# A change to a kernel

A Trainium2 kernel in raw Bass. Each change is traced through the code before it is run; then its result is given, and at the end why.

## The inputs

From the reference program:

~~~python
kernel_name = 'mk_macaron_d1_jaxref_r8_fdc018'
_drawn_inputs = setup_inputs
def setup_inputs(seed: int=0):
    np.random.seed(seed)
    _w = jnp.asarray
    def _L0_attn_setup():
        import jax, jax.numpy as jnp
        import numpy as np
        D_MODEL = 256
        N_HEADS = 16
        HEAD_DIM = D_MODEL // N_HEADS
        key = jax.random.key(seed)
        ks = jax.random.split(key, 5)
        b, l, d = (2, 256, D_MODEL)
        x = jax.random.normal(ks[0], (b, l, d), dtype=jnp.float32)
        s_qkv = 1.0 / np.sqrt(d)
        W_qkv = jax.random.uniform(ks[1], (3 * d, d), dtype=jnp.float32, minval=-s_qkv, maxval=s_qkv)
        b_qkv = jax.random.uniform(ks[2], (3 * d,), dtype=jnp.float32, minval=-s_qkv, maxval=s_qkv)
        W_out = jax.random.uniform(ks[3], (d, d), dtype=jnp.float32, minval=-s_qkv, maxval=s_qkv)
        b_out = jax.random.uniform(ks[4], (d,), dtype=jnp.float32, minval=-s_qkv, maxval=s_qkv)
        return {'x': x, 'W_qkv': W_qkv, 'b_qkv': b_qkv, 'W_out': W_out, 'b_out': b_out}
    _L0_attn_in = _L0_attn_setup()
    def _L0_ffn_setup():
        import jax, jax.numpy as jnp
        import numpy as np
        HIDDEN = 256
        N_EXPERTS = 8
        N_SHARED = 2
        TOP_K = 2
        MOE_FF = 176
        SHARED_FF = N_SHARED * MOE_FF
        SCALE = 2.5
        BATCH, SEQ = (2, 128)
        key = jax.random.key(seed)
        ks = jax.random.split(key, 8)
        s = 0.02
        return {'hidden_states': jax.random.normal(ks[0], (BATCH, SEQ, HIDDEN), jnp.float32), 'gate_w': jax.random.normal(ks[1], (N_EXPERTS, HIDDEN), jnp.float32) * s, 'shared_wg': jax.random.normal(ks[2], (SHARED_FF, HIDDEN), jnp.float32) * s, 'shared_wu': jax.random.normal(ks[3], (SHARED_FF, HIDDEN), jnp.float32) * s, 'shared_wd': jax.random.normal(ks[4], (HIDDEN, SHARED_FF), jnp.float32) * s, 'exp_wg': jax.random.normal(ks[5], (N_EXPERTS, MOE_FF, HIDDEN), jnp.float32) * s, 'exp_wu': jax.random.normal(ks[6], (N_EXPERTS, MOE_FF, HIDDEN), jnp.float32) * s, 'exp_wd': jax.random.normal(ks[7], (N_EXPERTS, HIDDEN, MOE_FF), jnp.float32) * s}
    _L0_ffn_in = _L0_ffn_setup()
    _d = {'L0_attn_x': _L0_attn_in['x'], 'L0_attn_W_qkv': _L0_attn_in['W_qkv'], 'L0_attn_b_qkv': _L0_attn_in['b_qkv'], 'L0_attn_W_out': _L0_attn_in['W_out'], 'L0_attn_b_out': _L0_attn_in['b_out'], 'L0_ffn_gate_w': _L0_ffn_in['gate_w'], 'L0_ffn_shared_wg': _L0_ffn_in['shared_wg'], 'L0_ffn_shared_wu': _L0_ffn_in['shared_wu'], 'L0_ffn_shared_wd': _L0_ffn_in['shared_wd'], 'L0_ffn_exp_wg': _L0_ffn_in['exp_wg'], 'L0_ffn_exp_wu': _L0_ffn_in['exp_wu'], 'L0_ffn_exp_wd': _L0_ffn_in['exp_wd']}
    _x0 = _d['L0_attn_x']
    _d['L0_attn_x'] = jax.random.normal(jax.random.fold_in(jax.random.key(seed), 1), (4, 1024, 256), dtype=_x0.dtype)
    del _x0
    return _d
def setup_inputs(seed=0):
    import zlib
    import numpy as np
    out = dict(_drawn_inputs(seed))
    spreads = {}
    factors = {'L0_ffn_shared_wg': 2.873,
     'L0_ffn_shared_wu': 2.839,
     'L0_ffn_shared_wd': 2.84,
     'L0_ffn_gate_w': 3.099,
     'L0_ffn_exp_wg': 2.689}
    for name, (base, spread) in spreads.items():
        noise = np.random.default_rng([zlib.crc32(name.encode()), seed]).standard_normal(out[name].shape)
        drawn = base * np.exp(spread * noise) if base else spread * noise
        out[name] = jnp.asarray(drawn.astype(out[name].dtype))
    for name, factor in factors.items():
        out[name] = (out[name] * factor).astype(out[name].dtype)
    return out
~~~

## The kernel

This version passes the check below. Parts that the changes do not touch are left out, as marked.

~~~python
from contextlib import ExitStack
import concourse.bass as bass
from concourse import mybir
ALU = mybir.AluOpType
ACT = mybir.ActivationFunctionType
AX = mybir.AxisListType
F32 = mybir.dt.float32
F32R = mybir.dt.float32r
BF16 = mybir.dt.bfloat16
I32 = mybir.dt.int32
U32 = mybir.dt.uint32
ds = bass.ds
P = 128
TOP_K = 2
PARTS = 3
# ... lines 16 to 26 left out
def since(n, k):
    return not isinstance(n, int) or n >= k
def until(n, k, total):
    return not isinstance(n, int) or n + k < total
def half(n, k):
    return n // 2 if isinstance(n, int) else (n - k % 2) // 2
# ... lines 33 to 37 left out
    def sem(name):
        made.append(nc.alloc_semaphore(f"{tag}_{name}"))
        return made[-1]
    stack.callback(clear)
    return sem
class Shapes:
    def __init__(self, x, w_up, w_down, gate):
# ... lines 45 to 54 left out
        self.HD = 16
        self.HEADS = self.D // self.HD
        self.G = self.HEADS // 4
        assert self.NS == 2 and self.NC == 2 and 2 * self.FH == self.FF and P // 2 < self.FH <= P and self.NT % 4 == 0 and self.NJ % 4 == 0
def feed_forward(nc, tag, S, X, ST, MV, ident, w_up, w_down, w_shared, gate, xn_dram, y_dram, out_dram):
    D, NT, NU, NS, FF, E, NJ, FH = S.D, S.NT, S.NU, S.NS, S.FF, S.E, S.NJ, S.FH
    NG = NT * TOP_K
    with ExitStack() as ctx:
        def sb(name, shape, dt=F32):
            return ctx.enter_context(nc.sbuf_tensor(f"{tag}_{name}", shape, dt))
# ... lines 65 to 77 left out
        NW = NT // 4
        assert NW <= NU <= NW + 2
        with ExitStack() as c1:
            sem = semaphores(nc, c1, f"{tag}1")
            def sb1(name, shape, dt=F32):
                return c1.enter_context(nc.sbuf_tensor(f"{tag}1_{name}", shape, dt))
            def ps1(name, shape):
                return c1.enter_context(nc.psum_tensor(f"{tag}1_{name}", shape, F32))
# ... lines 86 to 177 left out
            def raw_target(u, b):
                return 48 * (half(u, b) + 1) - 16 * b
# ... lines 180 to 183 left out
            def _(sp):
                sp.dma_start(GW[:, :, :], gate.rearrange("(c p) e -> p c e", p=P)).then_inc(gate_in, 16)
                def load_unit(u):
                    b = u % 2
                    if u >= 2:
                        sp.wait_ge(split_w, u - 1)
                    sp.dma_start(stage[:, b, :].rearrange("p (c f) -> p c f", c=2),
                                 w_up[:, u, :].rearrange("(c p) f -> p c f", p=P)).then_inc(raw_in[b], 16)
                    for at, rows, dst in down_parts(u):
                        src = w_shared[at:at + rows, :] if u < NS else w_down[u - NS, at:at + rows, :]
                        sp.dma_start(stageD[0:rows, b, dst, :], src).then_inc(raw_in[b], 16)
# ... lines 195 to 198 left out
                for k in range(2):
                    sp.wait_ge(xn_out[k], 16 * (NW // 2))
            @block.gpsimd
            def _(pool):
# ... lines 203 to 210 left out
                for u in range(NU):
# ... lines 212 to 216 left out
                    nc.gpsimd.tensor_tensor(WUl[:, :, wu], up, WUh[:, :, wu].bitcast(F32), ALU.subtract)
                    for _, rows, slot in down_parts(u):
# ... lines 219 to 224 left out
                        last = nc.gpsimd.tensor_tensor(lo, stageD[0:rows, b, slot, :], hi.bitcast(F32), ALU.subtract)
# ... lines 226 to 236 left out
            def _(act):
                act.wait_ge(rstd_in, 1)
                nc.scalar.activation(RSTD[:, :], RSTD[:, :], ACT.Sqrt).then_inc(rstd_out, 1)
                def x_high(w, k, i):
# ... lines 241 to 243 left out
                    nc.scalar.activation(xh[:, k, :, i * P:(i + 1) * P],
                                         ps_x[i][:, 0:D].rearrange("p (c n) -> p c n", c=2),
                                         ACT.Copy).then_inc(xh_done, 1)
                def weights_high(u, b):
                    act.wait_ge(raw_in[b], raw_target(u, b))
                    nc.scalar.activation(WUh[:, :, ds(u * (2 * FF), 2 * FF)],
                                         stage[:, b, :].rearrange("p (c f) -> p c f", c=2),
                                         ACT.Copy).then_inc(weights_hi, 1)
                    shared = isinstance(u, int) and u < NS
                    for _, rows, slot in down_parts(u if shared else NS):
# ... lines 254 to 257 left out
                        nc.scalar.activation(hi, stageD[0:rows, b, slot, :], ACT.Copy).then_inc(weights_hi, 1)
                for i in range(4):
                    x_high(0, 0, i)
                for w, k in steps(act, NW, 2):
# ... lines 262 to 264 left out
                    if until(w, 1, NW):
# ... lines 266 to 270 left out
                    nc.scalar.activation(LT[:, k, :], ps_lt[k][:, :], ACT.Copy).then_inc(lt_copied, 1)
                    weights_high(w, k)
                act.wait_ge(gate_done, NW)
                nc.scalar.activation(SC[:, :, :].rearrange("p t e -> p (t e)"), ps_gate[:, :],
                                     ACT.Sigmoid).then_inc(sig_done, 1)
                weights_high(NW, NW % 2)
                act.wait_ge(pre_done, 1)
                nc.scalar.activation(PRE[:, :], ps_count[:, 0, :], ACT.Copy).then_inc(pre_copied, 1)
                nc.scalar.activation(TOT[:, :], ps_count[:, 1, :], ACT.Copy).then_inc(pre_copied, 1)
                for u in range(NW + 1, NU):
                    weights_high(u, u % 2)
                act.wait_ge(slot_parts, 1)
                for n in range(8):
# ... lines 284 to 286 left out
                    nc.scalar.activation(TSEL[:, n % 2, :, 0, :], EQT[:, n % 2, :, :], ACT.Copy,
                                         scale=par_f[:, :]).then_inc(par_ids, 1)
            @block.vector
            def _(dve):
# ... lines 291 to 298 left out
                nc.vector.tensor_tensor(ADD[:, :], ident[0:2 * E, 0:E], ident[0:2 * E, E:2 * E], ALU.add)
                link(nc.vector.tensor_copy(GWhl[:, :, 0:E], GW[:, :, :]))
                nc.vector.tensor_tensor(GWhl[:, :, E:2 * E], GW[:, :, :], GWhl[:, :, 0:E].bitcast(F32),
                                        ALU.subtract).then_inc(gate_w, 1)
# ... lines 303 to 305 left out
                nc.vector.tensor_scalar(RSTD[:, :], MV[:, :, 1], EPS, None, ALU.add).then_inc(rstd_in, 1)
                dve.wait_ge(rstd_out, 1)
                link(nc.vector.reciprocal(RSTD[:, :], RSTD[:, :]))
                def normalise(w, k, i):
                    if since(w, 2):
                        dve.wait_ge(xT_done, 4 * w + i - 7)
                        if i == 0:
                            dve.wait_ge(xn_out[k], 16 * half(w, k))
                    t = 4 * w + i
                    nc.vector.tensor_scalar(XN[:, k, i, :], X2[:, ds(t * D, D)], MV2[:, ds(2 * t, 1)],
                                            RSTD[:, ds(t, 1)], ALU.subtract, ALU.mult).then_inc(xn_ready, 1)
                def x_low(w, k, i):
                    dve.wait_ge(xh_done, 4 * w + i + 1)
                    nc.vector.tensor_tensor(xl[:, k, :, i * P:(i + 1) * P],
                                            ps_x[i][:, 0:D].rearrange("p (c n) -> p c n", c=2),
                                            xh[:, k, :, i * P:(i + 1) * P].bitcast(F32),
                                            ALU.subtract).then_inc(xl_done, 1)
                for i in range(4):
                    normalise(0, 0, i)
                for w, k in steps(dve, NW, 2):
                    for i in range(4):
                        if until(w, 1, NW):
# ... lines 328 to 339 left out
                for k in range(TOP_K):
# ... lines 341 to 348 left out
                    if k == 0:
                        link(nc.vector.scalar_tensor_tensor(SC2[:, :, :], OH[:, 0, :, :], -4.0, SC[:, :, :],
                                                            ALU.mult, ALU.add))
                        src = SC2
                nc.vector.tensor_tensor(SEL[:, :, :].rearrange("p e t -> p t e"), OH[:, 0, :, :],
                                        OH[:, 1, :, :], ALU.add).then_inc(sel_done, 1)
                link(nc.vector.tensor_tensor(DEN[:, :], M12[:, 0, :], M12[:, 1, :], ALU.add))
                link(nc.vector.tensor_scalar(DEN[:, :], DEN[:, :], 1e-20, None, ALU.add))
# ... lines 357 to 364 left out
                link(nc.vector.tensor_tensor_scan(CUMf, ones_f[:, :], TOT[:, :], 0.0, ALU.mult, ALU.add))
                link(nc.vector.tensor_tensor(EXCf, CUMf, TOT[:, :], ALU.subtract))
                link(nc.vector.tensor_tensor(CNT[:, :], CUM[:, :, NT - 1], EXC[:, :, 0], ALU.subtract))
                link(nc.vector.tensor_scalar(CNTi[:, :], CNT[:, :], float(P - 1), None, ALU.add))
# ... lines 369 to 371 left out
                link(nc.vector.tensor_tensor_scan(CT[:, :], ones_f[:, 0:E], NTI[:, :], 0.0, ALU.mult, ALU.add))
                link(nc.vector.tensor_tensor(BASE[:, :], CT[:, :], NTI[:, :], ALU.subtract))
                link(nc.vector.scalar_tensor_tensor(BASE[:, :], BASE[:, :], float(P), EXC[:, :, 0],
                                                    ALU.mult, ALU.subtract))
                link(nc.vector.tensor_tensor(SLOTf, EXCf, PRE[:, :], ALU.add))
                link(nc.vector.tensor_tensor(SLOT[:, :, :], SLOT[:, :, :],
                                             BASE[:, :].unsqueeze(2).to_broadcast([P, E, NT]), ALU.add))
                for k in range(TOP_K):
                    link(nc.vector.tensor_tensor(EQ[:, :, :], OH[:, k, :, :],
                                                 SLOT[:, :, :].rearrange("p e t -> p t e"), ALU.mult))
                    link(nc.vector.tensor_reduce(SL[:, k, :], EQ[:, :, :], AX.X, ALU.add))
# ... lines 383 to 393 left out
                link(nc.vector.tensor_reduce(UF[:, :], GE[:, :, :], AX.X, ALU.add))
                link(nc.vector.tensor_scalar(unit_i[:, :], UF[:, :], float(E - 1), float(NS), ALU.min, ALU.add))
# ... lines 396 to 409 left out
                link(nc.vector.scalar_tensor_tensor(tok_u[:, :], tokf[:, NJ:2 * NJ], float(P), tokf[:, 0:NJ],
                                                    ALU.mult, ALU.add))
            @block.tensor
            def _(pe):
# ... lines 414 to 437 left out
                for w, k in steps(pe, NW, 2):
                    if until(w, 1, NW):
# ... lines 440 to 444 left out
                turn_logits(NW - 1, 1)
# ... lines 446 to 463 left out
def expert_stage(nc, tag, S, ident, WUh, WUl, WDh, WDl, tok_u, unit_i, xn_dram, y_dram):
    D, FF, NU, NS, NJ, FH = S.D, S.FF, S.NU, S.NS, S.NJ, S.FH
    with ExitStack() as c2:
        def sb(name, shape, dt=F32):
            return c2.enter_context(nc.sbuf_tensor(f"{tag}2_{name}", shape, dt))
        def ps(name):
            return [c2.enter_context(nc.psum_tensor(f"{tag}2_{name}{i}", [P, 512], F32)) for i in range(2)]
        sem = semaphores(nc, c2, f"{tag}2")
# ... lines 472 to 502 left out
        def _(sp):
            for j, k in steps(sp, NJ, 4):
                sp.wait_ge(y_copied, j + 1)
                sp.dma_start(y_dram[ds(j * P, P), :], YS[:, k, :]).then_inc(y_out[k], 16)
            for k in range(4):
                sp.wait_ge(y_out[k], 16 * (NJ // 4))
        @block.scalar
        def _(act):
            def y_copy(j, k):
# ... lines 512 to 514 left out
                nc.scalar.activation(YS[:, k, :], ps_y[k % 2][:, 0:D], ACT.Copy).then_inc(y_copied, 1)
            def x_high(j, k):
# ... lines 517 to 519 left out
                nc.scalar.activation(xs[0][:, k % 2, :], ps_x[k % 2][:, 0:D], ACT.Copy).then_inc(xh_done, 1)
            def h_high(j, k):
# ... lines 522 to 524 left out
                nc.scalar.activation(hs[0][:, k % 2, :], ps_h[k % 2][0:FH, 0:2 * P], ACT.Copy).then_inc(hh_done, 1)
# ... lines 526 to 541 left out
        def _(dve):
            def x_low(j, k):
                dve.wait_ge(xh_done, j + 1)
                nc.vector.tensor_tensor(xs[1][:, k % 2, :], ps_x[k % 2][:, 0:D],
                                        xs[0][:, k % 2, :].bitcast(F32), ALU.subtract).then_inc(xl_done, 1)
            def h_low(j, k):
                dve.wait_ge(hh_done, j + 1)
                nc.vector.tensor_tensor(hs[1][:, k % 2, :], ps_h[k % 2][0:FH, 0:2 * P],
                                        hs[0][:, k % 2, :].bitcast(F32), ALU.subtract).then_inc(hl_done, 1)
# ... lines 551 to 624 left out
def shared_stage(nc, tag, S, X, ST, MV, RSTD, W12, slots_u, ident, WUh, WUl, WSh, WSl, y_dram, out_dram):
# ... lines 626 to 628 left out
    with ExitStack() as c3:
        def sb(name, shape, dt=F32):
            return c3.enter_context(nc.sbuf_tensor(f"{tag}3_{name}", shape, dt))
        def ps(name):
            return [c3.enter_context(nc.psum_tensor(f"{tag}3_{name}{i}", [P, 512], F32)) for i in range(2)]
        sem = semaphores(nc, c3, f"{tag}3")
# ... lines 635 to 675 left out
        def _(sp):
            if out_dram is not None:
                for t, k in steps(sp, NT, 4):
                    sp.wait_ge(x_done, t + 1)
                    sp.dma_start(out_dram[ds(t * P, P), :], X2[:, ds(t * D, D)]).then_inc(stored, 16)
                sp.wait_ge(stored, 16 * NT)
        @block.scalar
        def _(act):
            def x_high(t, k):
# ... lines 685 to 687 left out
                nc.scalar.activation(xs[0][:, k % 2, :], ps_x[k % 2][:, 0:D], ACT.Copy).then_inc(xh_done, 1)
            def h_high(t, k):
# ... lines 690 to 692 left out
                nc.scalar.activation(hs[0][:, k % 2, :], ps_h[k % 2][:, 0:HC * P], ACT.Copy).then_inc(hh_done, 1)
# ... lines 694 to 706 left out
        def _(dve):
            nc.vector.memset(H[:, :, HF:HC * P], 0.0).then_inc(zeroed, 1)
            def normalise(t, k):
                if since(t, 4):
                    dve.wait_ge(xT_done, t - 3)
                nc.vector.tensor_scalar(XN[:, k, :], X2[:, ds(t * D, D)], MV2[:, ds(2 * t, 1)],
                                        RSTD[:, ds(t, 1)], ALU.subtract, ALU.mult).then_inc(xn_ready, 1)
            def x_low(t, k):
                dve.wait_ge(xh_done, t + 1)
                nc.vector.tensor_tensor(xs[1][:, k % 2, :], ps_x[k % 2][:, 0:D],
                                        xs[0][:, k % 2, :].bitcast(F32), ALU.subtract).then_inc(xl_done, 1)
            def h_low(t, k):
                dve.wait_ge(hh_done, t + 1)
                nc.vector.tensor_tensor(hs[1][:, k % 2, :], ps_h[k % 2][:, 0:HC * P],
                                        hs[0][:, k % 2, :].bitcast(F32), ALU.subtract).then_inc(hl_done, 1)
            def add_expert(t, k, c):
# ... lines 723 to 727 left out
                nc.vector.scalar_tensor_tensor(x_t, YG[:, k, c, :], W2[:, ds(t + c * NT, 1)], x_t,
                                               ALU.mult, ALU.add).then_inc(mixed, 1)
            def add_shared(t, k):
# ... lines 731 to 733 left out
                nc.vector.scalar_tensor_tensor(x_t, ps_y[k % 2][:, 0:D], HALF, x_t,
                                               ALU.mult, ALU.add).then_inc(x_done, 1)
# ... lines 736 to 789 left out
                    last = nc.tensor.matmul(ps_u[s][:, 0:2 * FF], xs[a][:, k % 2, c * P:(c + 1) * P],
                                            W_up[b][:, c, s * 2 * FF:(s + 1) * 2 * FF],
                                            start=i == 0, stop=i == len(plan) - 1)
                last.then_inc(up_done, 1)
            def transpose_h(t, k):
                pe.wait_ge(h_ready, 2 * t + 2)
                for c in range(HC):
                    last = nc.tensor.transpose(ps_h[k % 2][:, c * P:(c + 1) * P], H[:, k % 2, c * P:(c + 1) * P],
                                               ident[:, :])
                last.then_inc(hT_done, 1)
            def down(t, k):
                if since(t, 2):
                    pe.wait_ge(x_done, t - 1)
                pe.wait_ge(hl_done, t + 1)
                plan = split_passes(HC)
                for i, (c, a, b) in enumerate(plan):
                    rows = min(P, HF - c * P)
                    last = nc.tensor.matmul(ps_y[k % 2][:, 0:D], hs[a][0:rows, k % 2, c * P:(c + 1) * P],
                                            W_down[b][0:rows, c, :], start=i == 0, stop=i == len(plan) - 1)
                last.then_inc(y_done, 1)
            transpose_x(0, 0)
            pe.wait_ge(zeroed, 1)
            for t, k in steps(pe, NT, 4):
                up(t, k, 0)
                if until(t, 1, NT):
                    transpose_x(t + 1, (k + 1) % 4)
                if since(t, 1):
                    transpose_h(t - 1, (k - 1) % 4)
                up(t, k, 1)
                if since(t, 2):
                    down(t - 2, (k - 2) % 4)
            transpose_h(NT - 1, 3)
            down(NT - 2, 2)
            down(NT - 1, 3)
def attention(nc, S, X, ST, MV, ident, w_qkv, b_qk, b_v, w_out, b_out):
    with ExitStack() as ctx:
        V = ctx.enter_context(nc.sbuf_tensor("V", [P, S.NT, S.HEADS, S.HD + 1], F32))
        qk_dram = nc.dram_tensor("qk_scratch", (S.B, S.G, PARTS, P, S.L), BF16, kind="Internal").ap()
        x_dram = nc.dram_tensor("x_scratch", (S.T, S.D), F32, kind="Internal").ap()
        QO = [ctx.enter_context(nc.sbuf_tensor(f"QO{i}", [P, S.HEADS // S.G, S.L], BF16)) for i in range(4)]
        KO = [ctx.enter_context(nc.sbuf_tensor(f"KO{i}", [P, S.HEADS // S.G, S.L], BF16)) for i in range(4)]
        project_stage(nc, S, X, ST, MV, ident, w_qkv, b_qk, b_v, V, QO, KO, qk_dram, x_dram)
# ... lines 832 to 838 stand in the diff
    operand, src, at = (QO, q, 0) if n % 2 == 0 else (KO, kk, GF)
    eng.dma_start(operand[g % 4][part * HD:(part + 1) * HD, :, :].rearrange("e (h c) l -> e h c l", h=2),
                  qk_dram[g // S.G, g % S.G, src, at:at + GF, :]
                  .rearrange("(h e c) l -> e h c l", h=2, c=2)).then_inc(done, 16)
def project_stage(nc, S, X, ST, MV, ident, w_qkv, b_qk, b_v, V, QO, KO, qk_dram, x_dram):
    D, NT, HD, HEADS, G, L = S.D, S.NT, S.HD, S.HEADS, S.G, S.L
    GF = D // G
    W = 4 * P
    assert G == 4
    NW = S.T // W
    with ExitStack() as c:
        def sb(name, shape, dt=F32):
            return c.enter_context(nc.sbuf_tensor(f"p_{name}", shape, dt))
        def ps(name, n=2):
            return [c.enter_context(nc.psum_tensor(f"p_{name}{i}", [P, 512], F32)) for i in range(n)]
        sem = semaphores(nc, c, "p")
        WR = sb("WR", [P, 2, 3 * D])
        Wh = sb("Wh", [P, 2, 3 * D], F32R)
        Wl = sb("Wl", [P, 2, 3 * D], F32R)
        BQK = sb("BQK", [P, G])
        BV = sb("BV", [P, D])
# ... lines 860 to 866 stand in the diff
        MV2 = MV[:, :, :].rearrange("p t s -> p (t s)")
        V2 = V[:, :, :, :].rearrange("p t h e -> p (t h e)")
        weights_in = sem("weights_in")
        weights_hi = sem("weights_hi")
        weights = sem("weights")
        ones = sem("ones")
        chain = sem("chain")
        rstd_in = sem("rstd_in")
        rstd_out = sem("rstd_out")
        xn_ready = sem("xn_ready")
        xT_done = sem("xT_done")
        xh_done = sem("xh_done")
        xl_done = sem("xl_done")
        qk_done = sem("qk_done")
        part1_done = sem("part1_done")
        rest_done = sem("rest_done")
        part2_done = sem("part2_done")
# ... lines 884 to 890 stand in the diff
        @block.sync
        def _(sp):
            sp.dma_start(WR[:, :, :], w_qkv.rearrange("(c p) f -> p c f", p=P)).then_inc(weights_in, 16)
            sp.dma_start(BQK[:, :], b_qk).then_inc(weights_in, 16)
# ... lines 895 to 928 stand in the diff
            act.wait_ge(rstd_in, 1)
            nc.scalar.activation(RSTD[:, :], RSTD[:, :], ACT.Sqrt).then_inc(rstd_out, 1)
            act.wait_ge(weights_in, 48)
            for c in (1, 0):
                nc.scalar.activation(Wh[:, c, :], WR[:, c, :], ACT.Copy).then_inc(weights_hi, 1)
            def x_high(w, k, i):
                act.wait_ge(xT_done, 4 * w + i + 1)
                if i == 0 and since(w, 2):
                    act.wait_ge(v_done, 4 * w - 4)
# ... lines 938 to 946 stand in the diff
                for g in range(G):
# ... lines 948 to 960 stand in the diff
            def link(ins):
                count[0] += 1
                ins.then_inc(chain, 1)
                dve.wait_ge(chain, count[0])
            for t in range(NT):
                last = nc.vector.bn_aggr(MV[:, t, :], ST[:, t, :])
            link(last)
            nc.vector.tensor_scalar(RSTD[:, :], MV[:, :, 1], EPS, None, ALU.add).then_inc(rstd_in, 1)
            dve.wait_ge(rstd_out, 1)
            link(nc.vector.reciprocal(RSTD[:, :], RSTD[:, :]))
            dve.wait_ge(weights_in, 48)
            dve.wait_ge(ones, 1)
            def normalise(w, i):
                if since(w, 1):
                    dve.wait_ge(xT_done, 4 * w + i - 3)
                t = 4 * w + i
                nc.vector.tensor_scalar(XN[:, i, :], X2[:, ds(t * D, D)], MV2[:, ds(2 * t, 1)],
                                        RSTD[:, ds(t, 1)], ALU.subtract, ALU.mult).then_inc(xn_ready, 1)
            def x_low(w, k, i):
                dve.wait_ge(xh_done, 4 * w + i + 1)
                nc.vector.tensor_tensor(xs[1][:, k, :, i * P:(i + 1) * P],
                                        ps_x[i % 2][:, 0:D].rearrange("p (c n) -> p c n", c=2),
                                        xs[0][:, k, :, i * P:(i + 1) * P].bitcast(F32),
                                        ALU.subtract).then_inc(xl_done, 1)
            for i in range(4):
                normalise(0, i)
            dve.wait_ge(weights_hi, 2)
            nc.vector.tensor_tensor(Wl[:, 0, :], WR[:, 0, :], Wh[:, 0, :].bitcast(F32),
                                    ALU.subtract).then_inc(weights, 1)
            for i in range(4):
                x_low(0, 0, i)
            normalise(1, 0)
            for w, k in steps(dve, NW, 2):
                for g in range(G):
                    if g + 1 < G and until(w, 1, NW):
                        normalise(w + 1, g + 1)
                    if g + 1 == G and until(w, 2, NW):
                        normalise(w + 2, 0)
                    if until(w, 1, NW):
                        x_low(w + 1, 1 - k, g)
                    dve.wait_ge(part1_done, G * w + g + 1)
# ... lines 1002 to 1008 stand in the diff
                        V2[:, ds(t * (HEADS * (HD + 1)), HEADS * (HD + 1))]
                        .rearrange("p (h e) -> p h e", h=HEADS)[:, :, 0:HD],
                        ps_v[g % 2][:, 0:D].rearrange("p (h e) -> p h e", h=HEADS),
                        BV[:, :].rearrange("p (h e) -> p h e", h=HEADS), ALU.add).then_inc(v_copied, 1)
        @block.tensor
        def _(pe):
            Ws = (Wh, Wl)
            def transpose_x(w, i):
                pe.wait_ge(xn_ready, 4 * w + i + 1)
                if i >= 2 or since(w, 1):
                    pe.wait_ge(xl_done, 4 * w + i - 1)
                for c in range(2):
                    last = nc.tensor.transpose(ps_x[i % 2][:, c * P:(c + 1) * P],
                                               XN[:, i, c * P:(c + 1) * P], ident[:, :])
                last.then_inc(xT_done, 1)
            for i in range(4):
                transpose_x(0, i)
            pe.wait_ge(weights, 2)
            for w, k in steps(pe, NW, 2):
                pe.wait_ge(xl_done, 4 * w + 4)
                for g in range(G):
                    if until(w, 1, NW):
                        transpose_x(w + 1, g)
                    if g >= 2 or since(w, 1):
                        pe.wait_ge(rest_done, G * w + g - 1)
                    for i, (c, a, b) in enumerate(split_passes(2)):
                        wt = Ws[a][:, c, 2 * g * GF:2 * (g + 1) * GF]
                        last = nc.tensor.matmul(ps_qk[g % 2][:, :], wt, xs[b][:, k, c, :], start=i == 0, stop=i == 5)
                    last.then_inc(qk_done, 1)
                    if g >= 2 or since(w, 1):
                        pe.wait_ge(v_copied, 4 * w + g - 1)
                    for i, (c, a, b) in enumerate(split_passes(2)):
                        last = nc.tensor.matmul(ps_v[g % 2][:, 0:D], xs[a][:, k, c, g * P:(g + 1) * P],
                                                Ws[b][:, c, 2 * D:3 * D], start=i == 0, stop=i == 5)
                    last.then_inc(v_done, 1)
def softmax_stage(nc, S, ident, V, ATT, QO, KO, qk_dram):
    D, NT, HD, HEADS, G, L = S.D, S.NT, S.HD, S.HEADS, S.G, S.L
    NG = S.B * G
    NQ = L // P
    W = 512
    GH = HEADS // G
    GF = D // G
    V1 = HD + 1
    R = len(PAIRS) * HD
    RM = R + PARTS
    STRIPS = [slice(j * P // 4, (j + 1) * P // 4) for j in range(4)]
    SCALE = float(HD) ** -0.5
    NEG = -1e30
    B_STEPS = [(hf, i) for hf in range(2) for i in range(4 * hf + 4)]
    NB = len(B_STEPS)
    DIAGONAL = [n for n, (hf, i) in enumerate(B_STEPS) if i >= 4 * hf]
    A_UNITS = []
    for i in range(NQ):
        for s in range(1 + i // 4):
            keys = min((i + 1) * P - s * W, W)
            wide = W // keys
# ... lines 1065 to 1074 left out
    UNITS = [(n, h) for n in range(NB) for h in range(GH)]
    AHEAD = NA - 27
    a_order = [(1, v) for v in range(AHEAD, NA)] + [(2, v) for v in range(AHEAD)]
    v_order = [(1, n) for n in range(NB - V_LATE, NB)] + [(0, n) for n in range(NB - V_LATE)]
    A_AT, V_AT, USES = {}, {}, []
# ... lines 1080 to 1087 left out
    def slot_use(g, k, what, ahead, index=0):
        at = USES.index((what, ahead, index))
        if not isinstance(g, int):
            return FIRST - 1 + NU * g + at, (FIRST - 1 + NU * k + at) % SLOTS_A
        q = FIRST + sum(0 <= n + use[1] < NG for n in range(g + 1) for use in USES[:at if n == g else NU])
# ... lines 1093 to 1107 left out
    LOAD = 2 * len(PAIRS) * 16
    PLACE = PARTS * 16
    assert GH == 4 and D // G == 64 and GH * NB % RING == 0 and NB * 2 % SLOTS == 0 and NB == 2 * len(PAIRS)
    assert not a_order and not v_order and NU == NA + 3 and sum(map(sum, A_AFTER)) == NA
    with ExitStack() as c:
        def sb(name, shape, dt=F32):
            return c.enter_context(nc.sbuf_tensor(f"s_{name}", shape, dt))
        def ps(name, shape):
            return c.enter_context(nc.psum_tensor(f"s_{name}", shape, F32))
        sem = semaphores(nc, c, "s")
# ... lines 1118 to 1120 left out
        PR = sb("PR", [P, SLOTS, 2, W])
        MX = sb("MX", [P, GH, NQ, 2])
        NM = sb("NM", [P, GH * NQ])
        NMT = sb("NMT", [GH * NQ, P])
        NMR = sb("NMR", [GH * NQ, P])
        NMS = sb("NMS", [GH * NQ, PARTS, P], BF16)
        OS = sb("OS", [P, W])
        RC = sb("RC", [P, 2, 4, GH])
        identb = sb("identb", [P, P], BF16)
        zero_b = sb("zero_b", [P, GH, P], BF16)
        neg = sb("neg", [P, GH, P], BF16)
        ps_a = [ps(f"ps_a{i}", [P, W]) for i in range(SLOTS_A)]
        ps_b = [ps(f"ps_b{i}", [P, W]) for i in range(RING)]
        ps_o = ps("ps_o", [P, W])
        ATT2 = ATT[:, :, :].rearrange("p t d -> p (t d)")
        V2 = V[:, :, :, :].rearrange("p t h e -> p t (h e)")
        consts = sem("consts")
        presets = sem("presets")
        values = sem("values")
        operands = ring("operands", 4)
        a_done = sem("a_done")
        slot_read = sem("slot_read")
        max_ready = sem("max_ready")
        maxT_done = sem("maxT_done")
        max1_done = sem("max1_done")
        rest_done = sem("rest_done")
        max2_done = sem("max2_done")
        max3_done = sem("max3_done")
        max_rows = ring("max_rows", 4)
        b_done = sem("b_done")
        exp_done = sem("exp_done")
        masked = sem("masked")
        pv_done = sem("pv_done")
        o_copied = sem("o_copied")
        oT_done = sem("oT_done")
        recip = sem("recip")
        block = c.enter_context(nc.Block())
        def turn(g, k, back):
            return g - back, (k - back) % 4
        @block.sync
        def _(sp):
            def place_max(g):
                k = g % 4
# ... lines 1164 to 1169 stand in the diff
                    if g + 3 < NG:
                        if NB * g + n > 0:
                            sp.wait_ge(pv_done, NB * g + n)
                        load_operand(sp, S, QO, KO, qk_dram, g + 3, n, operands[(g + 3) % 4])
                    if n == MAX_N and g + 1 < NG:
                        place_max(g + 1)
        @block.gpsimd
        def _(pool):
            nc.gpsimd.memset(zero_b[:, :, :], 0.0).then_inc(consts, 1)
            pool.wait_ge(consts, 1)
            nc.gpsimd.affine_select(out=neg[:, :, :], in_=zero_b[:, :, :], compare_op=ALU.is_ge, fill=NEG, base=0,
                                    pattern=[[0, GH], [-1, P]], channel_multiplier=1).then_inc(consts, 1)
            nc.gpsimd.tensor_copy(identb[:, :], ident[:, :]).then_inc(consts, 1)
            def split_max(g):
                pool.wait_ge(slot_read, max_slot(g, g % 4)[0] + 1)
                if g >= 1:
                    pool.wait_ge(max_rows[(g - 1) % 4], PLACE * ((g - 1) // 4 + 1))
                nc.gpsimd.tensor_copy(NMS[:, 0, :], NMT[:, :]).then_inc(max1_done, 1)
                pool.wait_ge(max1_done, g + 1)
                nc.gpsimd.tensor_tensor(NMR[:, :], NMT[:, :], NMS[:, 0, :], ALU.subtract).then_inc(rest_done, 1)
                pool.wait_ge(rest_done, g + 1)
                nc.gpsimd.tensor_copy(NMS[:, 1, :], NMR[:, :]).then_inc(max2_done, 1)
                pool.wait_ge(max2_done, g + 1)
                nc.gpsimd.tensor_tensor(NMS[:, 2, :], NMR[:, :], NMS[:, 1, :], ALU.subtract).then_inc(max3_done, 1)
            def prepare(g):
                if g >= 4:
                    pool.wait_ge(pv_done, NB * (g - 3))
                batch = V2[:, ds(g // G * NQ, NQ), g % G * GH * V1:(g % G + 1) * GH * V1]
                nc.gpsimd.tensor_copy(VG[g % 4][:, :, :], batch).then_inc(values, 1)
            for g in range(3):
                prepare(g)
            split_max(0)
            for g in range(NG):
                k = g % 4
                for n in range(NB):
                    if n in DIAGONAL:
                        for pair in range(2):
                            u = 2 * n + pair
                            pool.wait_ge(exp_done, GH * NB * g + 2 * u + 2)
                            tile = PR[:, u % SLOTS, :, 0:P]
                            nc.gpsimd.affine_select(out=tile, in_=tile, compare_op=ALU.is_ge, fill=0.0, base=0,
                                                    pattern=[[0, 2], [1, P]], channel_multiplier=-1)\
# ... lines 1212 to 1217 left out
        def _(act):
            def copy_output(g, hf):
                act.wait_ge(pv_done, NB * g + (4 if hf == 0 else NB))
                if hf == 1 or since(g, 1):
                    act.wait_ge(oT_done, 2 * g + hf)
                nc.scalar.activation(OS[:, :], ps_o[:, :], ACT.Copy).then_inc(o_copied, 1)
            for g, k in steps(act, NG, 4):
                for n, h in UNITS:
                    hf, i = B_STEPS[n]
                    lo = max(0, i * P - hf * W)
                    u = GH * n + h
                    act.wait_ge(b_done, GH * NB * g + u + 1)
                    if h == 0 and (n >= SLOTS // 2 or since(g, 1)):
                        act.wait_ge(pv_done, NB * g + n + 1 - SLOTS // 2)
                    nc.scalar.activation(PR[:, u // 2 % SLOTS, u % 2, 0:W - lo], ps_b[u % RING][:, lo:W], ACT.Exp,
# ... lines 1233 to 1239 left out
        def _(dve):
# ... lines 1241 to 1263 left out
            def normalise(g, k, hf):
                turned = ps_a[out_slot(g, k, hf)[1]][:, :].rearrange("p (j h r) -> p j h r", j=4, h=GH)
                dve.wait_ge(oT_done, 2 * g + hf + 1)
                nc.vector.reciprocal(RC[:, hf, :, :], turned[:, :, :, HD]).then_inc(recip, 1)
                dve.wait_ge(recip, 2 * g + hf + 1)
                half_rows = ATT2[:, ds((quarter(g, k) * NQ + 4 * hf) * D, 4 * D)].rearrange("p (j d) -> p j d", j=4)
                nc.vector.tensor_tensor(
                    half_rows[:, :, k * GF:(k + 1) * GF].rearrange("p j (h e) -> p j h e", h=GH),
                    turned[:, :, :, 0:HD], RC[:, hf, :, :].unsqueeze(3).to_broadcast([P, 4, GH, HD]),
# ... lines 1273 to 1279 left out
            for g, k in steps(dve, NG, 4):
                for at in UNITS:
                    if at == OUT_1 and since(g, 1):
                        normalise(*turn(g, k, 1), 1)
                    if at == OUT_0:
                        normalise(g, k, 0)
                    if at == MAX_AT and until(g, 1, NG):
                        copy_max(g + 1, (k + 1) % 4)
                    for ahead, v in A_AT[at]:
# ... lines 1289 to 1294 left out
        def _(pe):
            def a_unit(g, k, v):
# ... lines 1297 to 1299 left out
                if v == 0 and since(g, EARLY):
                    pe.wait_ge(operands[k], LOAD * (quarter(g, k) + (k >= EARLY)))
# ... lines 1302 to 1308 left out
                for h in range(h0, h0 + heads):
                    at = (h - h0) * keys
                    for strip in STRIPS:
                        last = nc.tensor.matmul(ps_a[slot][strip, at:at + keys],
                                                QO[k][0:R, h, i * P + strip.start:i * P + strip.stop],
                                                KO[k][0:R, h, s * W:s * W + keys], start=not diagonal,
# ... lines 1315 to 1321 left out
            def b_unit(g, k, n, h):
                hf, i = B_STEPS[n]
                lo = max(0, i * P - hf * W)
# ... lines 1325 to 1327 left out
                if u >= RING or since(g, 1):
                    pe.wait_ge(exp_done, GH * NB * g + u + 1 - RING)
                for strip in STRIPS:
                    last = nc.tensor.matmul(ps_b[u % RING][strip, lo:W],
                                            KO[k][0:RM, h, i * P + strip.start:i * P + strip.stop],
                                            QO[k][0:RM, h, hf * W + lo:(hf + 1) * W], start=True, stop=True)
                last.then_inc(b_done, 1)
            def v_step(g, k, n):
                hf, i = B_STEPS[n]
                lo = max(0, i * P - hf * W)
# ... lines 1338 to 1341 left out
                pe.wait_ge(exp_done, GH * NB * g + GH * (n + 1))
                if n in DIAGONAL:
                    pe.wait_ge(masked, 2 * len(DIAGONAL) * g + 2 * DIAGONAL.index(n) + 2)
                for h in range(GH):
                    last = nc.tensor.matmul(ps_o[32 * h:32 * h + V1, lo:W], VG[k][:, i, h * V1:(h + 1) * V1],
                                            PR[:, (2 * n + h // 2) % SLOTS, h % 2, 0:W - lo],
# ... lines 1348 to 1363 left out
            for g, k in steps(pe, NG, 4):
                for at in UNITS:
                    b_unit(g, k, *at)
                    for back, n in V_AT[at]:
                        if since(g, back):
                            v_step(*turn(g, k, back), n)
                    if at == OUT_1 and since(g, 1):
                        turn_output(*turn(g, k, 1), 1)
                    if at == OUT_0:
                        turn_output(g, k, 0)
                    if at == MAX_AT and until(g, 1, NG):
                        turn_max(g + 1, (k + 1) % 4)
                    for ahead, v in A_AT[at]:
                        if until(g, ahead, NG):
                            a_unit(g + ahead, (k + ahead) % 4, v)
            for n in range(NB - V_LATE, NB):
                v_step(NG - 1, 3, n)
            turn_output(NG - 1, 3, 1)
def output_stage(nc, S, X, ST, ident, w_out, b_out, x_dram):
    D, NT = S.D, S.NT
    with ExitStack() as c:
        def sb(name, shape, dt=F32):
            return c.enter_context(nc.sbuf_tensor(f"o_{name}", shape, dt))
        def ps(name):
            return [c.enter_context(nc.psum_tensor(f"o_{name}{i}", [P, 512], F32)) for i in range(4)]
        sem = semaphores(nc, c, "o")
# ... lines 1390 to 1400 left out
        NW = NT // 4
        x_in = [sem(f"x_in{i}") for i in range(NW)]
        weights_in = sem("weights_in")
        weights = sem("weights")
# ... lines 1405 to 1414 left out
        def _(sp):
            sp.dma_start(WR[:, :, :], w_out.rearrange("(c p) f -> p c f", p=P)).then_inc(weights_in, 16)
            sp.dma_start(BO[:, :], b_out.rearrange("(a f) -> a f", a=1).to_broadcast([P, D])).then_inc(weights_in, 16)
            for w in range(NW):
                tiles = slice(4 * w, 4 * w + 4)
                sp.dma_start(XI[:, tiles, :], x_tiles[:, tiles, :]).then_inc(x_in[w], 16)
        @block.gpsimd
        def _(pool):
            pool.wait_ge(weights_in, 32)
            for w in range(NW):
                pool.wait_ge(x_in[w], 16)
                tiles = XI[:, 4 * w:4 * w + 4, :]
                nc.gpsimd.tensor_tensor(tiles, tiles, BO[:, :].unsqueeze(1).to_broadcast([P, 4, D]),
                                        ALU.add).then_inc(biased, 1)
        @block.scalar
        def _(act):
            def fix_rows(t, k):
                if since(t, 4):
                    act.wait_ge(xT_done, t - 3)
                nc.scalar.activation(AT[:, k, :], X2[:, ds(t * D, D)], ACT.Copy).then_inc(row_ready, 1)
            def x_high(t, k):
# ... lines 1436 to 1438 left out
                nc.scalar.activation(xs[0][:, k, :], ps_x[k][:, 0:D], ACT.Copy).then_inc(xh_done, 1)
# ... lines 1440 to 1448 left out
        def _(dve):
            dve.wait_ge(weights_in, 32)
            nc.vector.tensor_copy(Ws[0][:, :, :], WR[:, :, :]).then_inc(weights, 1)
            dve.wait_ge(weights, 1)
            nc.vector.tensor_tensor(Ws[1][:, :, :], WR[:, :, :], Ws[0][:, :, :].bitcast(F32),
                                    ALU.subtract).then_inc(weights, 1)
            def x_low(t, k):
                dve.wait_ge(xh_done, t + 1)
                nc.vector.tensor_tensor(xs[1][:, k, :], ps_x[k][:, 0:D], xs[0][:, k, :].bitcast(F32),
                                        ALU.subtract).then_inc(xl_done, 1)
# ... lines 1459 to 1461 left out
            for t, k in steps(dve, NT, 4):
# ... lines 1463 to 1470 left out
                nc.vector.tensor_tensor(x_t, ps_y[k][:, 0:D], XI2[:, ds(t * D, D)], ALU.add).then_inc(x_done, 1)
# ... lines 1472 to 1476 left out
        def _(pe):
# ... lines 1478 to 1484 left out
            pe.wait_ge(weights, 2)
# ... lines 1486 to 1495 left out
def macaron(nc, x, w_up, w_down, w_shared, gate, w_qkv, b_qk, b_v, w_out, b_out, out):
    S = Shapes(x, w_up, w_down, gate)
    x_rows = x.rearrange("b l d -> (b l) d")
    out_rows = out.rearrange("b l d -> (b l) d")
    with ExitStack() as ctx:
# ... lines 1501 to 1512 left out
        with nc.Block() as block:
            @block.sync
            def _(sp):
                for n in range(4):
                    sp.dma_start(X[:, tiles(n), :], x_tiles[:, tiles(n), :]).then_inc(x_in[n], 16)
# ... lines 1518 to 1568 left out
~~~

## The check

Each version is built for the chip and then run in the instruction-level simulator with its race detector on. The run must end, and the outputs must be finite and agree with the reference within bounds. A version can fail by a data race, a semaphore race, a deadlock, NaN or inf, wrong values, a read of memory that it has not written, or a refusal by the build. The simulator fills memory that was never written with NaN and refuses most reads of bytes that still belong to an earlier tile.

## Change 1, to the kernel above

~~~diff
--- before.py
+++ after.py
@@ -832,7 +832,7 @@
         softmax_stage(nc, S, ident, V, X, QO, KO, qk_dram)
         output_stage(nc, S, X, ST, ident, w_out, b_out, x_dram)
 PAIRS = ((0, 0), (0, 1), (1, 0), (1, 1), (0, 2), (2, 0))
-EARLY = 3
+EARLY = 2
 def load_operand(eng, S, QO, KO, qk_dram, g, n, done):
     HD, GF = S.HD, S.D // S.G
     part, (q, kk) = n // 2, PAIRS[n // 2]
@@ -860,7 +860,8 @@
         RSTD = sb("RSTD", [P, NT])
         XN = sb("XN", [P, 4, D])
         xs = [sb("xh", [P, 2, 2, W], F32R), sb("xl", [P, 2, 2, W], F32R)]
-        QK = sb("QK", [P, G, PARTS, W], BF16)
+        QK = sb("QK", [P, 2, G, PARTS, W], BF16)
+        ONE = sb("ONE", [len(PAIRS) * HD, P], BF16)
         REST = sb("REST", [P, 2, W])
         ps_x, ps_qk, ps_v = ps("ps_x"), ps("ps_qk"), ps("ps_v")
         X2 = X[:, :, :].rearrange("p t d -> p (t d)")
@@ -884,7 +885,8 @@
         part3_done = sem("part3_done")
         x_out = sem("x_out")
         early_in = sem("early_in")
-        qk_out = [sem(f"qk_out{i}") for i in range(G)]
+        filled = sem("filled")
+        qk_out = [[sem(f"qk_out{k}{g}") for g in range(G)] for k in range(2)]
         v_done = sem("v_done")
         v_copied = sem("v_copied")
         block = c.enter_context(nc.Block())
@@ -895,34 +897,38 @@
             sp.dma_start(BV[:, :], b_v.rearrange("(a f) -> a f", a=1)
                          .to_broadcast([P, D])).then_inc(weights_in, 16)
             sp.dma_start(x_dram.rearrange("(t p) d -> p t d", p=P), X[:, :, :]).then_inc(x_out, 16)
+            sp.wait_ge(ones, 2)
+            for k in range(4):
+                sp.dma_start(KO[k][len(PAIRS) * HD:len(PAIRS) * HD + PARTS, :, :], ONE[:, :]).then_inc(filled, 16)
             loads = [(g, n) for g in range(EARLY) for n in range(2 * len(PAIRS))]
             for n in range(NW * G):
                 w, g = n // G, n % G
-                for at, m in loads[3 * (n - 10):3 * (n - 9)] if n >= 10 else ():
+                for at, m in loads[n - 8:n - 7] if n >= 8 else ():
                     if m == 0:
-                        sp.wait_ge(qk_out[at], 32)
+                        for k in range(2):
+                            sp.wait_ge(qk_out[k][at], 16)
                     load_operand(sp, S, QO, KO, qk_dram, at, m, early_in)
                 cols = slice(w % 2 * W, (w % 2 + 1) * W)
                 sp.wait_ge(part3_done, n + 1)
                 sp.dma_start(qk_dram[w // 2, g, :, :, cols].rearrange("t p l -> p t l"),
-                             QK[:, g, :, :]).then_inc(qk_out[g], 16)
-            for i in range(G):
-                sp.wait_ge(qk_out[i], 16 * NW)
+                             QK[:, w % 2, g, :, :]).then_inc(qk_out[w % 2][g], 16)
+            for k in range(2):
+                for g in range(G):
+                    sp.wait_ge(qk_out[k][g], 16 * (NW // 2))
             sp.wait_ge(x_out, 16)
             sp.wait_ge(early_in, 16 * len(loads))
+            sp.wait_ge(filled, 16 * 4)
         @block.gpsimd
         def _(pool):
             nc.gpsimd.memset(V[:, :, :, HD:HD + 1], 1.0).then_inc(ones, 1)
+            nc.gpsimd.memset(ONE[:, :], 1.0).then_inc(ones, 1)
             pool.wait_ge(weights_hi, 1)
             nc.gpsimd.tensor_tensor(Wl[:, 1, :], WR[:, 1, :], Wh[:, 1, :].bitcast(F32),
                                     ALU.subtract).then_inc(weights, 1)
-            pool.wait_ge(weights, 2)
-            for k in range(4):
-                nc.gpsimd.memset(KO[k][len(PAIRS) * HD:len(PAIRS) * HD + PARTS, :, :], 1.0).then_inc(ones, 1)
-                pool.wait_ge(ones, k + 2)
             for n in range(NW * G):
                 pool.wait_ge(part2_done, n + 1)
-                nc.gpsimd.tensor_tensor(QK[:, n % G, 2, :], REST[:, n % 2, :], QK[:, n % G, 1, :],
+                parts = QK[:, n // G % 2, n % G, :, :]
+                nc.gpsimd.tensor_tensor(parts[:, 2, :], REST[:, n % 2, :], parts[:, 1, :],
                                         ALU.subtract).then_inc(part3_done, 1)
         @block.scalar
         def _(act):
@@ -938,9 +944,9 @@
                 nc.scalar.activation(xs[0][:, k, :, i * P:(i + 1) * P],
                                      ps_x[i % 2][:, 0:D].rearrange("p (c n) -> p c n", c=2),
                                      ACT.Copy).then_inc(xh_done, 1)
-            def part_2(n, g):
+            def part_2(n, k, g):
                 act.wait_ge(rest_done, n + 1)
-                nc.scalar.activation(QK[:, g, 1, :], REST[:, g % 2, :], ACT.Copy).then_inc(part2_done, 1)
+                nc.scalar.activation(QK[:, k, g, 1, :], REST[:, g % 2, :], ACT.Copy).then_inc(part2_done, 1)
             for i in range(4):
                 x_high(0, 0, i)
             for w, k in steps(act, NW, 2):
@@ -948,13 +954,13 @@
                     if until(w, 1, NW):
                         x_high(w + 1, 1 - k, g)
                     act.wait_ge(qk_done, G * w + g + 1)
-                    if since(w, 1):
-                        act.wait_ge(qk_out[g], 16 * w)
-                    nc.scalar.activation(QK[:, g, 0, :], ps_qk[g % 2][:, :], ACT.Identity,
+                    if since(w, 2):
+                        act.wait_ge(qk_out[k][g], 16 * half(w, k))
+                    nc.scalar.activation(QK[:, k, g, 0, :], ps_qk[g % 2][:, :], ACT.Identity,
                                          bias=BQK[:, g:g + 1]).then_inc(part1_done, 1)
                     if g >= 1 or since(w, 1):
-                        part_2(G * w + g - 1, (g - 1) % G)
-            part_2(G * NW - 1, G - 1)
+                        part_2(G * w + g - 1, k if g >= 1 else 1 - k, (g - 1) % G)
+            part_2(G * NW - 1, 1, G - 1)
         @block.vector
         def _(dve):
             count = [0]
@@ -1002,7 +1008,7 @@
                     if g >= 2 or since(w, 1):
                         dve.wait_ge(part3_done, G * w + g - 1)
                     nc.vector.scalar_tensor_tensor(REST[:, g % 2, :], ps_qk[g % 2][:, :], BQK[:, g:g + 1],
-                                                   QK[:, g, 0, :], ALU.add, ALU.subtract).then_inc(rest_done, 1)
+                                                   QK[:, k, g, 0, :], ALU.add, ALU.subtract).then_inc(rest_done, 1)
                     t = 4 * w + g
                     dve.wait_ge(v_done, t + 1)
                     nc.vector.tensor_tensor(
@@ -1164,6 +1170,9 @@
                 for r, ready in enumerate((max1_done, max2_done, max3_done)):
                     sp.wait_ge(ready, g + 1)
                     sp.dma_start(QO[k][R + r:R + r + 1, :, :], NMS[:, r, :]).then_inc(max_rows[k], 16)
+            for g in range(EARLY, 3):
+                for n in range(NB):
+                    load_operand(sp, S, QO, KO, qk_dram, g, n, operands[g])
             place_max(0)
             for g in range(NG):
                 for n in range(NB):
~~~

### Trace

1. Hunks in order.
 - `EARLY` goes 3 → 2. It sets which groups are loaded in `project_stage` and the `operands` waits in `a_unit`.
 - `QK` gains a leading dim of 2; `ONE` [96, 128] BF16 is new.
 - `filled` is new; `qk_out` becomes a 2 × 4 grid.
 - SP: a wait on `ones`, four fills of `KO[k]` rows 96:99, one early load per trip, stores from `QK[:, w % 2, g]`, new final waits.
 - Pool: `ONE` memset in; `weights` wait, KO memsets and their waits out; part 3 indexed by `n // G % 2`.
 - ScalarE: `part_2` takes `k`; the store wait becomes `since(w, 2)`, `16 * half(w, k)`. VectorE reads `QK[:, k, g, 0]`.
 - Softmax SP: groups `EARLY..2` are loaded before `place_max(0)`.

2. Numbers: x is (4, 1024, 256), so NT = 32, NW = 8, G = 4, NG = 16, R = 96, RM = 99, NB = 12. KO tiles are [128, 4, 1024] BF16.

3. Space. In the project stage, per partition: WR, Wh, Wl 18432; BQK 16; BV 1024; RSTD 128; XN 4096; xs 16384; QK 24576; ONE 256; REST 4096: together 69008. Outside it: X 32768, V 34816, QO and KO 65536, and ST, MV, ident about 1.5 KB. The sum is near 203.7 KB, against about 208 KiB usable by the Trainium skill's SBUF page. About 9 KB stay free. Allocations in lines 1501 to 1512 are left out, so the total is not exact, but only small tensors would be expected beyond those named in the calls.

4. Early load schedule. `loads` has 2 × 12 = 24 entries. `loads[n - 8:n - 7]` gives entry 0 at n = 8, entry 12 at n = 20, entry 23 at n = 31. All 24 go out, and `early_in` is awaited at 16 × 24 = 384. The count matches.

5. Does an early load read DRAM before the stores land? Group 0 needs w = 0 and 1, stored at n = 0 and n = 4 into `qk_out[0][0]` and `qk_out[1][0]`. At n = 8 the load precedes store 8 in SP order, so each semaphore holds only that one store, and 16 means it landed. Group 1 at n = 20: `qk_out[0][1]` has stores n = 1, 9, 17. Could partial increments of several stores make up 16? Store 9 follows `part3_done` 10, which follows ScalarE's part 1 for w = 2, which waited for `qk_out[0][1]` at 16 × 1. Each store on a semaphore is therefore issued only after the previous one completed. Same for n = 5 and n = 13. The skill's warning about two DMAs sharing a semaphore is met by that chain.

6. QK reuse. w = 0, 1: fresh slots, no wait. w = 2, k = 0: wait 16, store of w = 0. w = 3, k = 1: half = 1, store of w = 1. w = 7: 48, after stores w = 1, 3, 5. In a runtime loop `(n - k % 2) // 2` gives the same. Parts 1 and 2 of a slot are written after part 0 of the same unit, behind the same wait. Final waits are 16 × 4 per semaphore, and each has four stores. The slot is protected.

7. Do all engines name the same slot? `part_2(G * w + g - 1, k if g >= 1 else 1 - k, ...)`: for w = 1, g = 0 it treats n = 3 with k = 0, w of that unit being 0. Pool for n = 3: `3 // 4 % 2` = 0, group 3. For n = 4: slot 1, group 0; ScalarE there has k = 1. The tail is n = 31, slot 1, group 3, as is `w % 2` for w = 7. VectorE uses the loop's own k. REST keeps its old `part3_done` wait. The indices agree.

8. `ones`. VectorE still waits for 1, meaning V's memset, yet Pool now raises it twice in a row. Can the `ONE` memset supply the first increment? The GPSIMD page says a core starts N+1 once its share of N is finished, and an instruction completes when all eight cores have. Thus N+1 cannot complete before N, and the first increment is V's. SP's `ones` ≥ 2 covers `ONE` before the fills read it. No later increment exists.

9. Removed Pool waits. `weights` ≥ 2 ordered only the old KO memsets; PE still waits for `weights` 2. The `ones` waits covered those memsets' completion; `filled` ≥ 64 replaces them. Part 3 still follows `part2_done`, reached through PE and thus through both weight increments. SP's new wait depends on two unconditional memsets, so no cycle arises.

10. Fill shape: destination `KO[k][96:99, :, :]` is 3 × 4096 = 12288 elements; source 96 × 128 = 12288. Is the shape mismatch refused? The unchanged `place_max` copies `NMS[:, r, :]`, [32, 128], into [1, 4, 1024], so equal counts with unequal shapes can build. This fill differs in spanning three destination partitions; each side steps partitions in dim 0 only, as the DMA page requires. Dtypes are both BF16, so no cast. Every element is 1.0, so order cannot matter. Rows 0:96 taken by the loads are disjoint. SP waits for all four fills before the block ends, which also protects `ONE`'s bytes from the next stage.

11. Softmax with EARLY = 2. SP loads g = 2 as 12 DMAs on `operands[2]`, total LOAD = 192. PE waits `LOAD * (quarter + (k >= EARLY))`, with `quarter` taken as g // 4 (its body is left out): g = 2 → 192; g = 3 → 192; g = 4, k = 0 → 192 from the loop's first load; g = 6, k = 2 → 384. These match the deliveries. `since(g, EARLY)` is true for g = 2 as an integer. Groups 0 and 1 are complete through `early_in`.

12. Can the g = 2 loads hang or race? They precede any wait in softmax SP and read `qk_dram[0, 2]`, whose stores the project stage awaited. They write tiles 2 that no earlier code touched in rows 0:96. The next load there, g = 6, waits for `pv_done` ≥ 36, after group 2's reads. `place_max(0)` merely follows. The other new names, `qk_out` and `filled`, add five semaphores to this stage's printed list.

13. Weighing: no fault is found. The riskiest new access is the one-row-set fill of KO rows 96:99 from `ONE`, closed by `sp.wait_ge(ones, 2)` before it and `sp.wait_ge(filled, 16 * 4)` after it; the remaining doubt is the builder's handling of its shapes and the unseen space. Forecast: the version passes.

Verdict before the run: it passes the check (chance of passing: 86 in 100).

### Result

The version passed the check. It also gave the right result on a Trainium2 chip.

## Why change 1 passed

A near version failed with a semaphore race:

~~~text
SemaphoreRace: Activation (I-5938) waits for semaphore $125 p_qk_out0 >= 16, which can be met by SP (I-5682) (incremented it to 16) and also by SP (I-5690) (incremented it to 32): on hardware the wait may pass after either.
~~~

From that version to this one:

~~~diff
--- before.py
+++ after.py
@@ -887,5 +887,5 @@
         early_in = sem("early_in")
         filled = sem("filled")
-        qk_out = [sem(f"qk_out{i}") for i in range(G)]
+        qk_out = [[sem(f"qk_out{k}{g}") for g in range(G)] for k in range(2)]
         v_done = sem("v_done")
         v_copied = sem("v_copied")
@@ -906,12 +906,14 @@
                 for at, m in loads[n - 8:n - 7] if n >= 8 else ():
                     if m == 0:
-                        sp.wait_ge(qk_out[at], 32)
+                        for k in range(2):
+                            sp.wait_ge(qk_out[k][at], 16)
                     load_operand(sp, S, QO, KO, qk_dram, at, m, early_in)
                 cols = slice(w % 2 * W, (w % 2 + 1) * W)
                 sp.wait_ge(part3_done, n + 1)
                 sp.dma_start(qk_dram[w // 2, g, :, :, cols].rearrange("t p l -> p t l"),
-                             QK[:, w % 2, g, :, :]).then_inc(qk_out[g], 16)
-            for i in range(G):
-                sp.wait_ge(qk_out[i], 16 * NW)
+                             QK[:, w % 2, g, :, :]).then_inc(qk_out[w % 2][g], 16)
+            for k in range(2):
+                for g in range(G):
+                    sp.wait_ge(qk_out[k][g], 16 * (NW // 2))
             sp.wait_ge(x_out, 16)
             sp.wait_ge(early_in, 16 * len(loads))
@@ -954,5 +956,5 @@
                     act.wait_ge(qk_done, G * w + g + 1)
                     if since(w, 2):
-                        act.wait_ge(qk_out[g], 16 * (w - 1))
+                        act.wait_ge(qk_out[k][g], 16 * half(w, k))
                     nc.scalar.activation(QK[:, k, g, 0, :], ps_qk[g % 2][:, :], ACT.Identity,
                                          bias=BQK[:, g:g + 1]).then_inc(part1_done, 1)
~~~

The easiest place to break was the reuse of a `QK` slot. With two slots, the w = 1 store of a group goes out without any wait for its w = 0 store, so both can be in flight.

The near version counted both on one `qk_out[g]` and waited with `act.wait_ge(qk_out[g], 16 * (w - 1))`. At w = 2, g = 0 that is 16. The message says this wait can be met by I-5682 (to 16) or I-5690 (to 32); on `p_qk_out0` those counts belong to group 0's first and second stores, w = 0 and w = 1.

The deciding rule is the DMA page's: two DMAs in flight sharing a semaphore can reach a count before the earlier one has landed. ScalarE could then overwrite slot 0 while its store still reads it.

This version gives each slot and group its own semaphore, `.then_inc(qk_out[w % 2][g], 16)`, with `act.wait_ge(qk_out[k][g], 16 * half(w, k))`. At w = 2 it is 16 on `qk_out[0][g]`. The w = 2 store follows that wait through `part1_done`, `rest_done`, `part2_done` and `part3_done`, so each semaphore has one store in flight. Group 1's early-load waits, 16 on each of the two semaphores, rest on the same chain.

The kernel before the change had one slot and waited 16 * w from w = 1, which likewise kept one store in flight.

The trace in hindsight. The forecast was right. Steps 5 and 6 decided it: step 5 asked whether partial increments of several stores could make up 16, and closed it through ScalarE's wait; step 6 followed slot reuse to 48 at w = 7. Step 11 is false in "from the loop's first load": the loop's first load is group 3, at g = 0; group 4 comes at g = 1. Its 192 stands. That step also guesses the body of `quarter`, which is left out. The result settles step 13's open doubts: the fill's unequal shapes build, and the tensors fit.

To carry over. When a buffer is doubled so that two DMA stores can be outstanding, check for each wait on a store's semaphore that every increment it does not count is ordered after the wait or after the increments it counts; one semaphore per slot and group, with each store issued after a wait for the previous one on it, arranges that here.
